# A change to a kernel

A Trainium2 kernel in Tile. Each change is traced through the code before it is run; then its result is given, and at the end why.

## The inputs

From the reference program:

~~~python
kernel_name = 'mk_adj_preln_d2_adj_512_f85b59'
def setup_inputs(seed: int = 0):
    np.random.seed(seed)
    _w = jnp.asarray
    def _rec_inputs():
        import jax
        import jax.numpy as jnp
        _gk = jax.random.key(seed)
        x = -0.0003929 + 0.9999 * jax.random.normal(jax.random.fold_in(_gk, 1), (128, 128, 512), jnp.float32)
        _w = (1.0 + jnp.arange(128, dtype=jnp.float32)) ** -0.5
        _w = _w / _w.mean()
        _pij = jnp.clip(0.0625 * _w[:, None] * _w[None, :], 0.0, 1.0)
        _a = jax.random.uniform(jax.random.fold_in(_gk, 2), (128, 128)) < _pij
        _a = jnp.logical_or(_a, jnp.swapaxes(_a, -1, -2))
        _a = jnp.logical_or(_a, jnp.eye(128, dtype=bool))
        _af = _a.astype(jnp.float32)
        _af = _af * jax.random.uniform(jax.random.fold_in(_gk, 3), (128, 128), jnp.float32, 0.05, 1)
        adj = _af
        return x, adj
    x, adj = _rec_inputs()
    def _L0_gnn_setup():
        import jax, jax.numpy as jnp
        import numpy as np
        B, N, F_IN, F_OUT = (16, 2048, 512, 512)
        key = jax.random.key(seed)
        k1, k2, k3 = jax.random.split(key, 3)
        x = jax.random.normal(k1, (B, N, F_IN), dtype=jnp.float32)
        adj = jax.random.uniform(k2, (N, N), dtype=jnp.float32)
        bound = np.sqrt(6.0 / F_OUT)
        weight = jax.random.uniform(k3, (F_IN, F_OUT), dtype=jnp.float32, minval=-bound, maxval=bound)
        bias = jnp.zeros((F_OUT,), dtype=jnp.float32)
        return {'x': x, 'adj': adj, 'weight': weight, 'bias': bias}
    _L0_gnn_all = _L0_gnn_setup()
    _L0_gnn_in = {k: v for k, v in _L0_gnn_all.items() if k in ('weight', 'bias', )}
    del _L0_gnn_all
    def _L1_gnn_setup():
        import jax, jax.numpy as jnp
        import numpy as np
        B, N, D, H = (4, 2048, 512, 8)
        HD = D // H
        key = jax.random.key(seed)
        ks = jax.random.split(key, 10)
        x = jax.random.normal(ks[0], (B, N, D), dtype=jnp.float32)
        adj = (jax.random.uniform(ks[1], (N, N)) < 0.1).astype(jnp.float32)
        s = 1.0 / np.sqrt(D)
        Wq = jax.random.normal(ks[2], (D, D), dtype=jnp.float32) * s
        Wk = jax.random.normal(ks[3], (D, D), dtype=jnp.float32) * s
        Wv = jax.random.normal(ks[4], (D, D), dtype=jnp.float32) * s
        Wo = jax.random.normal(ks[5], (D, D), dtype=jnp.float32) * s
        bq = jnp.zeros((D,), jnp.float32)
        bk = jnp.zeros((D,), jnp.float32)
        bv = jnp.zeros((D,), jnp.float32)
        bo = jnp.zeros((D,), jnp.float32)
        return {'x': x, 'adj': adj, 'Wq': Wq, 'bq': bq, 'Wk': Wk, 'bk': bk, 'Wv': Wv, 'bv': bv, 'Wo': Wo, 'bo': bo}
    _L1_gnn_all = _L1_gnn_setup()
    _L1_gnn_in = {k: v for k, v in _L1_gnn_all.items() if k in ('Wq', 'bq', 'Wk', 'bk', 'Wv', 'bv', 'Wo', 'bo', )}
    del _L1_gnn_all
    return {
        "x": x,
        "adj": adj,
        "L0_gnn_weight": _L0_gnn_in["weight"],
        "L0_gnn_bias": _L0_gnn_in["bias"],
        "L1_gnn_Wq": _L1_gnn_in["Wq"],
        "L1_gnn_bq": _L1_gnn_in["bq"],
        "L1_gnn_Wk": _L1_gnn_in["Wk"],
        "L1_gnn_bk": _L1_gnn_in["bk"],
        "L1_gnn_Wv": _L1_gnn_in["Wv"],
        "L1_gnn_bv": _L1_gnn_in["bv"],
        "L1_gnn_Wo": _L1_gnn_in["Wo"],
        "L1_gnn_bo": _L1_gnn_in["bo"],
    }
~~~

## The kernel

This version passes the check below.

~~~python
from contextlib import ExitStack
import concourse.bass as bass
import concourse.tile as tile
from concourse import mybir
from concourse.masks import make_identity
from concourse._compat import with_exitstack
F32 = mybir.dt.float32
AF = mybir.ActivationFunctionType
ALU = mybir.AluOpType
AX = mybir.AxisListType
EPS = 1e-5
NEG = 1e9
A11, A12, S1, A22, S2, S3, S4 = range(7)
W11, W21, W22, T1, T2, T3, T4 = range(7)
PRODUCTS = ((A11, W11), (A12, W21), (S1, T1), (S2, T2), (A22, T4), (S3, T3), (S4, W22))
@with_exitstack
def kernel_body(
    ctx: ExitStack,
    tc: tile.TileContext,
    x: bass.AP,
    adj: bass.AP,
    w0: bass.AP,
    b0: bass.AP,
    wq: bass.AP,
    bq: bass.AP,
    wk: bass.AP,
    bk: bass.AP,
    wv: bass.AP,
    bv: bass.AP,
    wo: bass.AP,
    bo: bass.AP,
    out: bass.AP,
):
    nc = tc.nc
    B, N, D = x.shape
    P = 128
    H = 8
    HD = D // H
    NC = D // P
    GB = 4
    NG = B // GB
    SCALE = HD ** -0.5
    const = ctx.enter_context(tc.tile_pool(name="const", bufs=1))
    xp = ctx.enter_context(tc.tile_pool(name="xp", bufs=8))
    hp = ctx.enter_context(tc.tile_pool(name="hp", bufs=3))
    op = ctx.enter_context(tc.tile_pool(name="op", bufs=1))
    qp = ctx.enter_context(tc.tile_pool(name="qp", bufs=1))
    ap = ctx.enter_context(tc.tile_pool(name="ap", bufs=3))
    tp = ctx.enter_context(tc.tile_pool(name="tp", bufs=2))
    sp = ctx.enter_context(tc.tile_pool(name="sp", bufs=6))
    ps_c = ctx.enter_context(tc.tile_pool(name="ps_c", bufs=4, space=bass.MemoryType.PSUM))
    ps_t = ctx.enter_context(tc.tile_pool(name="ps_t", bufs=2, space=bass.MemoryType.PSUM))
    ps_s = ctx.enter_context(tc.tile_pool(name="ps_s", bufs=1, space=bass.MemoryType.PSUM))
    def small_bank(name):
        return ps_t.tile([P, 512], F32, tag="bank", name=name)
    adj_sb = const.tile([P, N], F32, name="adj_sb")
    nc.sync.dma_start(adj_sb, adj)
    xts = {}
    def load_x(g):
        for half in range(2):
            t = xp.tile([P, 2, D], F32, tag="xt", name=f"xt_{g}_{half}")
            b = g * GB + 2 * half
            nc.sync.dma_start(t, x[b : b + 2].rearrange("b n f -> n b f"))
            xts[g, half] = t
    load_x(0)
    w_sb = {}
    w12 = {}
    def load_w(name, w):
        t = const.tile([P, 7, 2, 256], F32, name=f"w_{name}")
        u = hp.tile([P, 2, 256], F32, tag="h", name=f"w12_{name}")
        q = w.rearrange("(k c p) (o f) -> k o p c f", p=P, c=2, f=256)
        nc.scalar.dma_start(t[:, W11], q[0, 0])
        nc.scalar.dma_start(u, q[0, 1])
        nc.scalar.dma_start(t[:, W22], q[1, 1])
        nc.scalar.dma_start(t[:, W21], q[1, 0])
        w_sb[name], w12[name] = t, u
    def combine_w(name):
        t, u = w_sb[name], w12[name]
        nc.vector.tensor_tensor(t[:, T1], u, t[:, W11], ALU.subtract)
        nc.vector.tensor_tensor(t[:, T2], t[:, W22], t[:, T1], ALU.subtract)
        nc.vector.tensor_tensor(t[:, T3], t[:, W22], u, ALU.subtract)
        nc.vector.tensor_tensor(t[:, T4], t[:, W21], t[:, T2], ALU.subtract)
    def load_b(name, b):
        t = const.tile([P, D], F32, name=f"b_{name}")
        nc.scalar.dma_start(t, b.partition_broadcast(P))
        return t
    load_w("0", w0)
    b0_bc = load_b("0", b0)
    ident = const.tile([P, P], F32, name="ident")
    make_identity(nc, ident)
    mhalf = const.tile([P, 2], F32, name="mhalf")
    nc.vector.memset(mhalf, -0.5)
    deg = const.tile([P, 1], F32, name="deg")
    nc.vector.tensor_reduce(deg, adj_sb, AX.X, ALU.add)
    pos = const.tile([P, 1], F32, name="pos")
    nc.vector.tensor_scalar(pos, deg, 0.0, None, ALU.is_gt)
    degc = const.tile([P, 1], F32, name="degc")
    nc.vector.tensor_scalar(degc, deg, 1.1754944e-38, None, ALU.max)
    dis = const.tile([P, 1], F32, name="dis")
    nc.gpsimd.tensor_tensor(dis, degc, mhalf[:, 0:1], ALU.pow)
    disz = const.tile([P, 1], F32, name="disz")
    nc.vector.tensor_tensor(disz, dis, pos, ALU.mult)
    an = const.tile([P, N], F32, name="an")
    nc.vector.tensor_scalar(an, adj_sb, disz, None, ALU.mult)
    pt_an = small_bank("pt_an")
    nc.tensor.transpose(pt_an[:, :N], an, ident)
    ant = const.tile([P, N], F32, name="ant")
    nc.vector.tensor_scalar(ant, pt_an[:, :N], disz, None, ALU.mult)
    msk = const.tile([P, N], F32, name="msk")
    nc.vector.tensor_scalar(msk, adj_sb, 1.0, NEG, ALU.subtract, ALU.mult)
    combine_w("0")
    def norm_scale_shift(src, name):
        st = sp.tile([P, 2, 6], F32, tag="st", name=f"st_{name}")
        mv = sp.tile([P, 2, 2], F32, tag="mv", name=f"mv_{name}")
        for j in range(2):
            nc.vector.bn_stats(st[:, j, :], src[:, j, :])
            nc.vector.bn_aggr(mv[:, j, :], st[:, j, :])
        ve = sp.tile([P, 2], F32, tag="ve", name=f"ve_{name}")
        nc.vector.tensor_scalar(ve, mv[:, :, 1], EPS, None, ALU.add)
        rs = sp.tile([P, 2], F32, tag="rs", name=f"rs_{name}")
        nc.gpsimd.tensor_tensor(rs, ve, mhalf, ALU.pow)
        nb = sp.tile([P, 2], F32, tag="nb", name=f"nb_{name}")
        nc.vector.scalar_tensor_tensor(nb, mv[:, :, 0], -1.0, rs, ALU.mult, ALU.mult)
        return rs, nb
    def normalised(src, j, scale_shift, name):
        rs, nb = scale_shift
        h = hp.tile([P, D], F32, tag="h", name=name)
        nc.scalar.activation(h, src[:, j, :], AF.Relu, bias=nb[:, j : j + 1], scale=rs[:, j : j + 1])
        return h
    def add_bias(t, bias):
        nc.gpsimd.tensor_tensor(t, t, bias.unsqueeze(1).to_broadcast([P, 2, D]), ALU.add)
    def operands(name):
        return op.tile([P, 7, 2, 2, P], F32, tag=f"op_{name[0]}", name=f"op_{name}")
    def blocks_of(t, b):
        half, j = divmod(b, 2)
        return t[:, 2 * half : 2 * half + 2, :, j, :]
    def combine_a(t):
        nc.vector.tensor_tensor(t[:, S3], t[:, A11], t[:, S1], ALU.subtract)
        nc.vector.tensor_tensor(t[:, S1], t[:, S1], t[:, A22], ALU.add)
        nc.vector.tensor_tensor(t[:, S2], t[:, S1], t[:, A11], ALU.subtract)
        nc.vector.tensor_tensor(t[:, S4], t[:, A12], t[:, S2], ALU.subtract)
    def products(bank, a, w, n, first, weights_stay):
        i, k = PRODUCTS[n]
        for c in range(2):
            for r in range(2):
                if weights_stay:
                    lhsT, rhs = w[:, k, c, r * P : (r + 1) * P], a[:, i, c].rearrange("p j n -> p (j n)")
                else:
                    lhsT, rhs = a[:, i, c, r, :], w[:, k, c, :]
                nc.tensor.matmul(
                    bank[:, r, :],
                    lhsT,
                    rhs,
                    start=first and c == 0 and r == 0,
                    stop=True,
                    skip_group_check=True,
                )
    def projection(name, a, w, first_read, second_read, weights_stay):
        banks = {}
        def step(n):
            def bank(key):
                if key not in banks:
                    banks[key] = ps_c.tile([P, 2, 256], F32, tag="chain", name=f"c{key}_{name}")
                return banks[key]
            key = "abdacad"[n]
            fresh = key not in banks
            t = bank(key)
            products(t, a(), w_sb[w], n, fresh, weights_stay)
            if n == 0:
                first_read((0, 0), t)
            elif n == 1:
                second_read((0, 0), t)
            elif n == 2:
                first_read((1, 1), t)
            elif n == 3:
                first_read((0, 1), t)
            elif n == 4:
                first_read((1, 0), t)
            elif n == 5:
                second_read((1, 0), t)
                second_read((1, 1), t)
            else:
                second_read((0, 1), t)
        return [lambda n=n: step(n) for n in range(7)]
    scale1, op_a, op_h, op_o = {}, {}, {}, {}
    def ln1(g, half):
        scale1[g, half] = norm_scale_shift(xts[g, half], f"1_{g}_{half}")
    def gcn_mix(g, b):
        half, j = divmod(b, 2)
        if b == 0:
            op_a[g] = operands(f"a_{g}")
        h = normalised(xts[g, half], j, scale1[g, half], f"h_{g}_{b}")
        pa = small_bank(f"pa_{g}_{b}")
        for c in range(NC):
            nc.tensor.matmul(pa[:, c * P : (c + 1) * P], h[:, c * P : (c + 1) * P], ant, start=True, stop=True)
        nc.vector.tensor_copy(blocks_of(op_a[g], b), pa.rearrange("p (y c n) -> p y c n", y=2, c=2))
        if j == 1:
            add_bias(xts[g, half], b0_bc)
        if b == GB - 1:
            combine_a(op_a[g])
    def residual_reads(g):
        def read(block, bank):
            half, y = block
            t = xts[g, half][:, :, y * 256 : (y + 1) * 256]
            nc.vector.tensor_tensor(t, bank, t, ALU.add)
        return read
    def gcn_weight(g):
        read = residual_reads(g)
        return projection(f"w_{g}", lambda: op_a[g], "0", read, read, False)
    h2s = {}
    def ln2(g, half):
        t = xts[g, half]
        s = norm_scale_shift(t, f"2_{g}_{half}")
        h2s[g, half] = s
    def transpose_h(g, b):
        half, j = divmod(b, 2)
        if b == 0:
            op_h[g] = operands(f"h_{g}")
        h2 = normalised(xts[g, half], j, h2s[g, half], f"h2_{g}_{b}")
        pt = small_bank(f"pt_{g}_{b}")
        for c in range(NC):
            nc.tensor.transpose(pt[:, c * P : (c + 1) * P], h2[:, c * P : (c + 1) * P], ident)
        nc.scalar.copy(blocks_of(op_h[g], b), pt.rearrange("p (y c n) -> p y c n", y=2, c=2))
        if j == 1:
            add_bias(xts[g, half], bo_bc)
        if b == GB - 1:
            combine_a(op_h[g])
    qs, ks, vs = {}, {}, {}
    def qk(g, i):
        nm, store = (("q", qs), ("k", ks))[i]
        def region(block):
            half, y = block
            return store[g][:, 2 * y : 2 * y + 2, half * 256 : (half + 1) * 256]
        def first_read(block, bank):
            if g not in store:
                store[g] = qp.tile([P, NC, GB * P], F32, tag=nm, name=f"{nm}_{g}")
            dst = region(block)
            for r in range(2):
                oc = 2 * block[1] + r
                nc.scalar.activation(
                    dst[:, r, :], bank[:, r, :], AF.Identity, bias=bqk[:, i, oc : oc + 1], scale=1.0
                )
        def second_read(block, bank):
            dst = region(block)
            nc.vector.tensor_tensor(dst, bank, dst, ALU.add)
        return projection(f"{nm}_{g}", lambda: op_h[g], nm, first_read, second_read, True)
    def values(g):
        def region(block):
            half, y = block
            return vs[g][:, 2 * half : 2 * half + 2, y * 256 : (y + 1) * 256]
        def first_read(block, bank):
            if g not in vs:
                vs[g] = qp.tile([P, GB, D], F32, tag="v", name=f"v_{g}")
            nc.scalar.copy(region(block), bank)
        def second_read(block, bank):
            dst = region(block)
            nc.vector.tensor_tensor(dst, bank, dst, ALU.add)
        return projection(f"v_{g}", lambda: op_h[g], "v", first_read, second_read, False)
    atts, aTs = {}, {}
    def scores(g, b):
        cols = slice(b * P, (b + 1) * P)
        pss = ps_s.tile([P, 2, NC, P], F32, tag="pss", name=f"pss_{g}_{b}")
        for c in range(NC):
            for p in range(2):
                rows = slice(p * HD, (p + 1) * HD)
                nc.tensor.matmul(pss[:, p, c, :], qs[g][rows, c, cols], ks[g][rows, c, cols], start=True, stop=True)
        att = ap.tile([P, H, P], F32, tag="att", name=f"att_{g}_{b}")
        nc.vector.scalar_tensor_tensor(
            att,
            pss.rearrange("q p c k -> q (p c) k"),
            SCALE,
            msk.unsqueeze(1).to_broadcast([P, H, P]),
            ALU.mult,
            ALU.add,
        )
        nmx = sp.tile([P, H], F32, tag="nmx", name=f"nmx_{g}_{b}")
        nc.vector.tensor_reduce(nmx, att, AX.X, ALU.max, negate=True)
        sm = sp.tile([P, H], F32, tag="sm", name=f"sm_{g}_{b}")
        for h in range(H):
            nc.scalar.activation(
                att[:, h, :], att[:, h, :], AF.Exp, bias=nmx[:, h : h + 1], scale=1.0, accum_out=sm[:, h : h + 1]
            )
        rsm = sp.tile([P, H], F32, tag="rsm", name=f"rsm_{g}_{b}")
        nc.vector.reciprocal(rsm, sm)
        nc.gpsimd.tensor_tensor(att, att, rsm.unsqueeze(2).to_broadcast([P, H, P]), ALU.mult)
        atts[g, b] = att
    def transpose_att(g, b):
        att = atts.pop((g, b))
        aT = tp.tile([P, H, P], F32, tag="aT", name=f"aT_{g}_{b}")
        for p in range(2):
            pt = small_bank(f"paT_{g}_{b}_{p}")
            for c in range(NC):
                nc.tensor.transpose(pt[:, c * P : (c + 1) * P], att[:, p * NC + c, :], ident)
            dst = aT[:, p * NC : (p + 1) * NC, :].rearrange("k c q -> k (c q)")
            if p == 0:
                nc.scalar.copy(dst, pt)
            else:
                nc.vector.tensor_copy(dst, pt)
        aTs[g, b] = aT
    def attend(g, b):
        if b == 0:
            op_o[g] = operands(f"o_{g}")
        aT = aTs.pop((g, b))
        po = small_bank(f"po_{g}_{b}")
        for c in range(NC):
            for p in range(2):
                h = 2 * c + p
                nc.tensor.matmul(
                    po[p * HD : (p + 1) * HD, c * P : (c + 1) * P],
                    vs[g][:, b, h * HD : (h + 1) * HD],
                    aT[:, p * NC + c, :],
                    start=True,
                    stop=True,
                )
        nc.scalar.copy(blocks_of(op_o[g], b), po.rearrange("p (y c n) -> p y c n", y=2, c=2))
        if b == GB - 1:
            combine_a(op_o[g])
    def attention_out(g):
        read = residual_reads(g)
        return projection(f"y_{g}", lambda: op_o[g], "o", read, read, False)
    def store(g):
        for half in range(2):
            b = g * GB + 2 * half
            nc.sync.dma_start(out[b : b + 2].rearrange("b n f -> n b f"), xts.pop((g, half)))
    def small(t, place):
        n, a, p = t + 1, t, t - 1
        return {
            "W0": [(attend, p, 0)],
            "W1": [(transpose_h, a, 2)],
            "W2": [(transpose_att, p, 2)],
            "W3": [(transpose_h, a, 3)],
            "W4": [(attend, p, 1)],
            "W6": [(transpose_att, p, 3)],
            "Q0": [(attend, p, 2), (ln2, n, 0)],
            "Q1": [(ln2, n, 1), (ln1, n + 1, 0)],
            "Q2": [(ln1, n + 1, 1)],
            "Q3": [(attend, p, 3)],
            "K0": [(gcn_mix, n + 1, 0)],
            "K2": [(gcn_mix, n + 1, 1)],
            "K4": [(gcn_mix, n + 1, 2)],
            "K6": [(gcn_mix, n + 1, 3)],
            "V1": [(scores, a, 0)],
            "V5": [(scores, a, 1)],
            "Y1": [(transpose_att, a, 0)],
            "Y2": [(scores, a, 2)],
            "Y3": [(transpose_h, n, 0)],
            "Y5": [(transpose_att, a, 1), (transpose_h, n, 1)],
            "Y6": [(scores, a, 3)],
        }.get(place, [])
    def steps(t, place):
        for f, g, *rest in small(t, place):
            if 0 <= g < NG:
                f(g, *rest)
    with tc.manual_schedule(engines={mybir.EngineType.PE}):
        ln1(0, 0)
        ln1(0, 1)
        for b in range(GB):
            gcn_mix(0, b)
        for name, w in (("q", wq), ("k", wk), ("v", wv), ("o", wo)):
            load_w(name, w)
            if name == "q":
                bqk = const.tile([P, 2, NC], F32, name="bqk")
                with nc.allow_non_contiguous_dma(reason="two bias vectors, once"):
                    nc.scalar.dma_start(bqk[:, 0, :], bq.rearrange("(c p) -> p c", p=P))
                    nc.scalar.dma_start(bqk[:, 1, :], bk.rearrange("(c p) -> p c", p=P))
            if name == "o":
                bo_bc = load_b("o", bo)
                bv_c = const.tile([P, NC], F32, name="bv_c")
                with nc.allow_non_contiguous_dma(reason="one bias vector, once"):
                    nc.scalar.dma_start(bv_c, bv.rearrange("(c p) -> p c", p=P))
                bvb = hp.tile([P, NC, P], F32, tag="h", name="bvb")
                nc.vector.tensor_copy(bvb, bv_c.unsqueeze(2).to_broadcast([P, NC, P]))
                pb = small_bank("pb")
                t, u = w_sb["o"], w12["o"]
                for y, rows in enumerate(((t[:, W11], t[:, W21]), (u, t[:, W22]))):
                    for c in range(NC):
                        nc.tensor.matmul(
                            pb[:, y * 256 : (y + 1) * 256],
                            bvb[:, c, :],
                            rows[c // 2][:, c % 2, :],
                            start=(c == 0),
                            stop=(c == NC - 1),
                        )
                nc.vector.tensor_tensor(bo_bc, pb, bo_bc, ALU.add)
            combine_w(name)
        for t in range(-1, NG + 1):
            if 0 <= t + 2 < NG:
                load_x(t + 2)
            for kind, g, seven in (
                ("W", t + 1, gcn_weight),
                ("Q", t, lambda g: qk(g, 0)),
                ("K", t, lambda g: qk(g, 1)),
                ("V", t, values),
                ("Y", t - 1, attention_out),
            ):
                dense = seven(g) if 0 <= g < NG else [None] * 7
                for n in range(7):
                    steps(t, f"{kind}{n}")
                    if dense[n] is not None:
                        dense[n]()
            if 0 <= t - 1 < NG:
                store(t - 1)
_INS = [
    "x",
    "adj",
    "L0_gnn_weight",
    "L0_gnn_bias",
    "L1_gnn_Wq",
    "L1_gnn_bq",
    "L1_gnn_Wk",
    "L1_gnn_bk",
    "L1_gnn_Wv",
    "L1_gnn_bv",
    "L1_gnn_Wo",
    "L1_gnn_bo",
]
_OUTS = [((128, 128, 512), "float32")]
def kernel(**inputs):
    import numpy as _np
    import concourse.bacc as _bacc
    import concourse.tile as _tile
    from concourse import mybir as _mybir
    from concourse.bass_utils import run_bass_kernel_spmd as _run
    nc = _bacc.Bacc("TRN2", target_bir_lowering=False, num_devices=1)
    arrays, args = {}, []
    for name in _INS:
        a = _np.ascontiguousarray(inputs[name])
        arrays[f"in_{name}_dram"] = a
        args.append(nc.dram_tensor(f"in_{name}_dram", a.shape, _mybir.dt.from_np(a.dtype), kind="ExternalInput").ap())
    for i, (shape, dtype) in enumerate(_OUTS):
        dt = _mybir.dt.from_np(_np.dtype(dtype))
        args.append(nc.dram_tensor(f"out_{i}_dram", shape, dt, kind="ExternalOutput").ap())
    with _tile.TileContext(nc) as tc:
        kernel_body(tc, *args)
    r = _run(nc, [arrays], core_ids=[0])
    got = tuple(r.results[0][f"out_{i}_dram"] for i in range(len(_OUTS)))
    return got[0]
~~~

## The check

Each version is built for the chip and then run in the instruction-level simulator with its race detector on. The run must end, and the outputs must be finite and agree with the reference within bounds. A version can fail by a data race, a semaphore race, a deadlock, NaN or inf, wrong values, a read of memory that it has not written, or a refusal by the build. The simulator fills memory that was never written with NaN and refuses most reads of bytes that still belong to an earlier tile. Tile gives a tile its slot at its first write; tiles of one tag take their slots in the order in which the code first writes them, while other ready work may be reordered; a deadlock over slots is found when the kernel is built.

## Change 1, to the kernel above

~~~diff
--- before.py
+++ after.py
@@ -62,53 +62,80 @@
             b = g * GB + 2 * half
             nc.sync.dma_start(t, x[b : b + 2].rearrange("b n f -> n b f"))
             xts[g, half] = t
+    w_sb, w12 = {}, {}
+    def load_w(name, w, spare):
+        t = const.tile([P, 7, 2, 256], F32, name=f"w_{name}")
+        q = w.rearrange("(k c p) (o f) -> k o p c f", p=P, c=2, f=256)
+        nc.sync.dma_start(t[:, W11], q[0, 0])
+        nc.sync.dma_start(t[:, W21], q[1, 0])
+        nc.sync.dma_start(spare, q[0, 1])
+        nc.sync.dma_start(t[:, W22], q[1, 1])
+        w_sb[name], w12[name] = t, spare
+    def load_b(name, b):
+        t = const.tile([P, D], F32, name=f"b_{name}")
+        nc.sync.dma_start(t, b.partition_broadcast(P))
+        return t
+    spare = [ap.tile([P, 2, 2, 256], F32, tag="att", name=f"w12_{i}") for i in range(3)]
     load_x(0)
-    w_sb = {}
-    w12 = {}
-    def load_w(name, w):
-        t = const.tile([P, 7, 2, 256], F32, name=f"w_{name}")
-        u = hp.tile([P, 2, 256], F32, tag="h", name=f"w12_{name}")
-        q = w.rearrange("(k c p) (o f) -> k o p c f", p=P, c=2, f=256)
-        nc.scalar.dma_start(t[:, W11], q[0, 0])
-        nc.scalar.dma_start(u, q[0, 1])
-        nc.scalar.dma_start(t[:, W22], q[1, 1])
-        nc.scalar.dma_start(t[:, W21], q[1, 0])
-        w_sb[name], w12[name] = t, u
+    load_w("0", w0, spare[0][:, 0])
+    b0_bc = load_b("0", b0)
+    load_x(1)
+    load_w("q", wq, spare[1][:, 0])
+    bqk = const.tile([P, 2, NC], F32, name="bqk")
+    with nc.allow_non_contiguous_dma(reason="two bias vectors, once"):
+        nc.sync.dma_start(bqk[:, 0, :], bq.rearrange("(c p) -> p c", p=P))
+        nc.sync.dma_start(bqk[:, 1, :], bk.rearrange("(c p) -> p c", p=P))
+    load_w("k", wk, spare[1][:, 1])
+    load_w("o", wo, spare[2][:, 0])
+    bo_bc = load_b("o", bo)
+    bv_c = const.tile([P, NC], F32, name="bv_c")
+    with nc.allow_non_contiguous_dma(reason="one bias vector, once"):
+        nc.sync.dma_start(bv_c, bv.rearrange("(c p) -> p c", p=P))
+    load_w("v", wv, spare[2][:, 1])
+    ident = const.tile([P, P], F32, name="ident")
+    mhalf = const.tile([P, 2], F32, name="mhalf")
+    ant = const.tile([P, N], F32, name="ant")
+    msk = const.tile([P, N], F32, name="msk")
+    def constants():
+        make_identity(nc, ident)
+        nc.vector.memset(mhalf, -0.5)
+        deg = const.tile([P, 1], F32, name="deg")
+        nc.vector.tensor_reduce(deg, adj_sb, AX.X, ALU.add)
+        degc = const.tile([P, 1], F32, name="degc")
+        nc.vector.tensor_scalar(degc, deg, 1.1754944e-38, None, ALU.max)
+        dis = const.tile([P, 1], F32, name="dis")
+        nc.gpsimd.tensor_tensor(dis, degc, mhalf[:, 0:1], ALU.pow)
+        pos = const.tile([P, 1], F32, name="pos")
+        nc.vector.tensor_scalar(pos, deg, 0.0, None, ALU.is_gt)
+        nc.vector.tensor_scalar(msk, adj_sb, 1.0, NEG, ALU.subtract, ALU.mult)
+        disz = const.tile([P, 1], F32, name="disz")
+        nc.vector.tensor_tensor(disz, dis, pos, ALU.mult)
+        an = const.tile([P, N], F32, name="an")
+        nc.vector.tensor_scalar(an, adj_sb, disz, None, ALU.mult)
+        pt_an = small_bank("pt_an")
+        nc.tensor.transpose(pt_an[:, :N], an, ident)
+        nc.vector.tensor_scalar(ant, pt_an[:, :N], disz, None, ALU.mult)
     def combine_w(name):
         t, u = w_sb[name], w12[name]
         nc.vector.tensor_tensor(t[:, T1], u, t[:, W11], ALU.subtract)
         nc.vector.tensor_tensor(t[:, T2], t[:, W22], t[:, T1], ALU.subtract)
+        nc.vector.tensor_tensor(t[:, T4], t[:, W21], t[:, T2], ALU.subtract)
         nc.vector.tensor_tensor(t[:, T3], t[:, W22], u, ALU.subtract)
-        nc.vector.tensor_tensor(t[:, T4], t[:, W21], t[:, T2], ALU.subtract)
-    def load_b(name, b):
-        t = const.tile([P, D], F32, name=f"b_{name}")
-        nc.scalar.dma_start(t, b.partition_broadcast(P))
-        return t
-    load_w("0", w0)
-    b0_bc = load_b("0", b0)
-    ident = const.tile([P, P], F32, name="ident")
-    make_identity(nc, ident)
-    mhalf = const.tile([P, 2], F32, name="mhalf")
-    nc.vector.memset(mhalf, -0.5)
-    deg = const.tile([P, 1], F32, name="deg")
-    nc.vector.tensor_reduce(deg, adj_sb, AX.X, ALU.add)
-    pos = const.tile([P, 1], F32, name="pos")
-    nc.vector.tensor_scalar(pos, deg, 0.0, None, ALU.is_gt)
-    degc = const.tile([P, 1], F32, name="degc")
-    nc.vector.tensor_scalar(degc, deg, 1.1754944e-38, None, ALU.max)
-    dis = const.tile([P, 1], F32, name="dis")
-    nc.gpsimd.tensor_tensor(dis, degc, mhalf[:, 0:1], ALU.pow)
-    disz = const.tile([P, 1], F32, name="disz")
-    nc.vector.tensor_tensor(disz, dis, pos, ALU.mult)
-    an = const.tile([P, N], F32, name="an")
-    nc.vector.tensor_scalar(an, adj_sb, disz, None, ALU.mult)
-    pt_an = small_bank("pt_an")
-    nc.tensor.transpose(pt_an[:, :N], an, ident)
-    ant = const.tile([P, N], F32, name="ant")
-    nc.vector.tensor_scalar(ant, pt_an[:, :N], disz, None, ALU.mult)
-    msk = const.tile([P, N], F32, name="msk")
-    nc.vector.tensor_scalar(msk, adj_sb, 1.0, NEG, ALU.subtract, ALU.mult)
-    combine_w("0")
+    def output_bias():
+        bvb = hp.tile([P, NC, P], F32, tag="h", name="bvb")
+        nc.vector.tensor_copy(bvb, bv_c.unsqueeze(2).to_broadcast([P, NC, P]))
+        pb = small_bank("pb")
+        t, u = w_sb["o"], w12["o"]
+        for y, rows in enumerate(((t[:, W11], t[:, W21]), (u, t[:, W22]))):
+            for c in range(NC):
+                nc.tensor.matmul(
+                    pb[:, y * 256 : (y + 1) * 256],
+                    bvb[:, c, :],
+                    rows[c // 2][:, c % 2, :],
+                    start=(c == 0),
+                    stop=(c == NC - 1),
+                )
+        nc.vector.tensor_tensor(bo_bc, pb, bo_bc, ALU.add)
     def norm_scale_shift(src, name):
         st = sp.tile([P, 2, 6], F32, tag="st", name=f"st_{name}")
         mv = sp.tile([P, 2, 2], F32, tag="mv", name=f"mv_{name}")
@@ -129,16 +156,16 @@
         return h
     def add_bias(t, bias):
         nc.gpsimd.tensor_tensor(t, t, bias.unsqueeze(1).to_broadcast([P, 2, D]), ALU.add)
-    def operands(name):
-        return op.tile([P, 7, 2, 2, P], F32, tag=f"op_{name[0]}", name=f"op_{name}")
+    def operands(tag, name):
+        return op.tile([P, 7, 2, 2, P], F32, tag=tag, name=name)
     def blocks_of(t, b):
         half, j = divmod(b, 2)
         return t[:, 2 * half : 2 * half + 2, :, j, :]
-    def combine_a(t):
-        nc.vector.tensor_tensor(t[:, S3], t[:, A11], t[:, S1], ALU.subtract)
-        nc.vector.tensor_tensor(t[:, S1], t[:, S1], t[:, A22], ALU.add)
-        nc.vector.tensor_tensor(t[:, S2], t[:, S1], t[:, A11], ALU.subtract)
-        nc.vector.tensor_tensor(t[:, S4], t[:, A12], t[:, S2], ALU.subtract)
+    def combine_a(engine, t):
+        engine.tensor_tensor(t[:, S3], t[:, A11], t[:, S1], ALU.subtract)
+        engine.tensor_tensor(t[:, S1], t[:, S1], t[:, A22], ALU.add)
+        engine.tensor_tensor(t[:, S2], t[:, S1], t[:, A11], ALU.subtract)
+        engine.tensor_tensor(t[:, S4], t[:, A12], t[:, S2], ALU.subtract)
     def products(bank, a, w, n, first, weights_stay):
         i, k = PRODUCTS[n]
         for c in range(2):
@@ -188,16 +215,16 @@
     def gcn_mix(g, b):
         half, j = divmod(b, 2)
         if b == 0:
-            op_a[g] = operands(f"a_{g}")
+            op_a[g] = operands("op_o" if g == 1 else "op_a", f"op_a_{g}")
         h = normalised(xts[g, half], j, scale1[g, half], f"h_{g}_{b}")
         pa = small_bank(f"pa_{g}_{b}")
         for c in range(NC):
             nc.tensor.matmul(pa[:, c * P : (c + 1) * P], h[:, c * P : (c + 1) * P], ant, start=True, stop=True)
-        nc.vector.tensor_copy(blocks_of(op_a[g], b), pa.rearrange("p (y c n) -> p y c n", y=2, c=2))
+        nc.scalar.copy(blocks_of(op_a[g], b), pa.rearrange("p (y c n) -> p y c n", y=2, c=2))
         if j == 1:
             add_bias(xts[g, half], b0_bc)
         if b == GB - 1:
-            combine_a(op_a[g])
+            combine_a(nc.vector if g < 2 else nc.gpsimd, op_a[g])
     def residual_reads(g):
         def read(block, bank):
             half, y = block
@@ -215,7 +242,7 @@
     def transpose_h(g, b):
         half, j = divmod(b, 2)
         if b == 0:
-            op_h[g] = operands(f"h_{g}")
+            op_h[g] = operands("op_h", f"op_h_{g}")
         h2 = normalised(xts[g, half], j, h2s[g, half], f"h2_{g}_{b}")
         pt = small_bank(f"pt_{g}_{b}")
         for c in range(NC):
@@ -224,7 +251,7 @@
         if j == 1:
             add_bias(xts[g, half], bo_bc)
         if b == GB - 1:
-            combine_a(op_h[g])
+            combine_a(nc.vector, op_h[g])
     qs, ks, vs = {}, {}, {}
     def qk(g, i):
         nm, store = (("q", qs), ("k", ks))[i]
@@ -297,9 +324,12 @@
             else:
                 nc.vector.tensor_copy(dst, pt)
         aTs[g, b] = aT
-    def attend(g, b):
+    def attend(g, b0):
+        for b in (b0, b0 + 1):
+            attend_one(g, b)
+    def attend_one(g, b):
         if b == 0:
-            op_o[g] = operands(f"o_{g}")
+            op_o[g] = operands("op_a" if g == NG - 1 else "op_o", f"op_o_{g}")
         aT = aTs.pop((g, b))
         po = small_bank(f"po_{g}_{b}")
         for c in range(NC):
@@ -314,90 +344,84 @@
                 )
         nc.scalar.copy(blocks_of(op_o[g], b), po.rearrange("p (y c n) -> p y c n", y=2, c=2))
         if b == GB - 1:
-            combine_a(op_o[g])
+            combine_a(nc.vector if g == NG - 1 else nc.gpsimd, op_o[g])
     def attention_out(g):
         read = residual_reads(g)
         return projection(f"y_{g}", lambda: op_o[g], "o", read, read, False)
     def store(g):
-        for half in range(2):
+        for half in (1, 0):
             b = g * GB + 2 * half
             nc.sync.dma_start(out[b : b + 2].rearrange("b n f -> n b f"), xts.pop((g, half)))
-    def small(t, place):
-        n, a, p = t + 1, t, t - 1
-        return {
-            "W0": [(attend, p, 0)],
-            "W1": [(transpose_h, a, 2)],
-            "W2": [(transpose_att, p, 2)],
-            "W3": [(transpose_h, a, 3)],
-            "W4": [(attend, p, 1)],
-            "W6": [(transpose_att, p, 3)],
-            "Q0": [(attend, p, 2), (ln2, n, 0)],
-            "Q1": [(ln2, n, 1), (ln1, n + 1, 0)],
-            "Q2": [(ln1, n + 1, 1)],
-            "Q3": [(attend, p, 3)],
-            "K0": [(gcn_mix, n + 1, 0)],
-            "K2": [(gcn_mix, n + 1, 1)],
-            "K4": [(gcn_mix, n + 1, 2)],
-            "K6": [(gcn_mix, n + 1, 3)],
-            "V1": [(scores, a, 0)],
-            "V5": [(scores, a, 1)],
-            "Y1": [(transpose_att, a, 0)],
-            "Y2": [(scores, a, 2)],
-            "Y3": [(transpose_h, n, 0)],
-            "Y5": [(transpose_att, a, 1), (transpose_h, n, 1)],
-            "Y6": [(scores, a, 3)],
-        }.get(place, [])
+    plan = {}
+    def at(slot, place, f, *args):
+        plan.setdefault((slot, place), []).append((f, *args))
+    for g in range(NG):
+        last = g == NG - 1
+        if g == 1:
+            for half in range(2):
+                at(-1, "W0", ln1, g, half)
+            for b in range(GB):
+                at(-1, ("W1", "W2", "W4", "W5")[b], gcn_mix, g, b)
+        elif g > 1:
+            at(g - 2, "Q1", ln1, g, 0)
+            at(g - 2, "Q2", ln1, g, 1)
+            for b in range(GB):
+                at(g - 2, ("K0", "K2", "K4", "K6")[b], gcn_mix, g, b)
+        at(g - 1, "Q0", ln2, g, 0)
+        at(g - 1, "Q0", ln2, g, 1)
+        for b in range(GB):
+            at(*((g, ("W3", "W4", "W5", "W6")[b]) if g == 0 else (g - (b < 2), ("Y2", "Y4", "W0", "W3")[b])), transpose_h, g, b)
+        for b in range(GB):
+            if b == 3 and not last:
+                at(g + 1, "W2", scores, g, b)
+                at(g + 1, "W2", attend, g, 0)
+                at(g + 1, "V0", attend, g, 2)
+            else:
+                at(g, ("V0", "V3", "V5", "Y2")[b] if last else ("V0", "V5", "Y3")[b], scores, g, b)
+        if last:
+            for b in range(3):
+                at(g, ("Y1", "Y3", "Y6")[b], transpose_att, g, b)
+            at(g, "Y5", attend, g, 0)
+            at(g + 1, "W0", transpose_att, g, 3)
+            at(g + 1, "W0", attend, g, 2)
+        else:
+            for b in range(GB):
+                at(g + b // 2, ("Y1", "Y5", "W4", "Q3")[b], transpose_att, g, b)
     def steps(t, place):
-        for f, g, *rest in small(t, place):
-            if 0 <= g < NG:
-                f(g, *rest)
+        for f, *args in plan.get((t, place), ()):
+            f(*args)
     with tc.manual_schedule(engines={mybir.EngineType.PE}):
-        ln1(0, 0)
-        ln1(0, 1)
-        for b in range(GB):
-            gcn_mix(0, b)
-        for name, w in (("q", wq), ("k", wk), ("v", wv), ("o", wo)):
-            load_w(name, w)
-            if name == "q":
-                bqk = const.tile([P, 2, NC], F32, name="bqk")
-                with nc.allow_non_contiguous_dma(reason="two bias vectors, once"):
-                    nc.scalar.dma_start(bqk[:, 0, :], bq.rearrange("(c p) -> p c", p=P))
-                    nc.scalar.dma_start(bqk[:, 1, :], bk.rearrange("(c p) -> p c", p=P))
-            if name == "o":
-                bo_bc = load_b("o", bo)
-                bv_c = const.tile([P, NC], F32, name="bv_c")
-                with nc.allow_non_contiguous_dma(reason="one bias vector, once"):
-                    nc.scalar.dma_start(bv_c, bv.rearrange("(c p) -> p c", p=P))
-                bvb = hp.tile([P, NC, P], F32, tag="h", name="bvb")
-                nc.vector.tensor_copy(bvb, bv_c.unsqueeze(2).to_broadcast([P, NC, P]))
-                pb = small_bank("pb")
-                t, u = w_sb["o"], w12["o"]
-                for y, rows in enumerate(((t[:, W11], t[:, W21]), (u, t[:, W22]))):
-                    for c in range(NC):
-                        nc.tensor.matmul(
-                            pb[:, y * 256 : (y + 1) * 256],
-                            bvb[:, c, :],
-                            rows[c // 2][:, c % 2, :],
-                            start=(c == 0),
-                            stop=(c == NC - 1),
-                        )
-                nc.vector.tensor_tensor(bo_bc, pb, bo_bc, ALU.add)
-            combine_w(name)
+        with tc.manual_schedule(
+            engines={mybir.EngineType.DVE, mybir.EngineType.Activation, mybir.EngineType.Pool}
+        ):
+            constants()
+            ln1(0, 0)
+            gcn_mix(0, 0)
+            gcn_mix(0, 1)
+            ln1(0, 1)
+            combine_w("0")
+            gcn_mix(0, 2)
+            gcn_mix(0, 3)
         for t in range(-1, NG + 1):
-            if 0 <= t + 2 < NG:
+            if 2 <= t + 2 < NG:
                 load_x(t + 2)
-            for kind, g, seven in (
+            for kind, g, dense_of in (
                 ("W", t + 1, gcn_weight),
                 ("Q", t, lambda g: qk(g, 0)),
                 ("K", t, lambda g: qk(g, 1)),
                 ("V", t, values),
                 ("Y", t - 1, attention_out),
             ):
-                dense = seven(g) if 0 <= g < NG else [None] * 7
+                dense = dense_of(g) if 0 <= g < NG else [None] * 7
                 for n in range(7):
                     steps(t, f"{kind}{n}")
                     if dense[n] is not None:
                         dense[n]()
+                if (t, kind) == (-1, "W"):
+                    combine_w("q")
+                    output_bias()
+                    for name in "kvo":
+                        combine_w(name)
             if 0 <= t - 1 < NG:
                 store(t - 1)
 _INS = [
~~~

### Trace

1. The diff in order.
 - Hunk 1: all weight and bias loads move to `nc.sync`. W12 goes to halves of three `spare` tiles of tag `att`, `load_x(1)` comes early, and `constants()` and `output_bias()` become functions. In `combine_w`, T4 now comes before T3.
 - Hunk 2: `operands(tag, name)` and `combine_a(engine, t)`.
 - `gcn_mix`: `op_a_1` uses tag `op_o`, the copy is on ScalarE, and the combine is on Pool for g≥2.
 - `transpose_h`: spelling only.
 - `attend`: two batches per call, `op_o_31` uses tag `op_a`, and the combine is on Pool except for g=31.
 - `store`: halves in order 1, 0.
 - `small` becomes the table `plan`. The start-up moves into a nested `manual_schedule`, and the `load_x` bound changes.

2. Spare tiles. `[P, 2, 2, 256]` is 1024 fp32, 4096 bytes, the same as `att` `[P, H, P]`; `ap` has bufs=3, so all three fit with no growth. W12 lands as: "0" in spare[0][:,0], q and k in the halves of spare[1], o and v in the halves of spare[2]. Nothing touches spare[0][:,1]. Does any score tile come before the last reader? The readers are `combine_w` and `output_bias`, all traced by the end of W at t=-1. The first `att` tile is `scores(0,0)` at t=0, V0. The order holds.

3. W12 layout. `q[0, 1]` has shape [p, c, f] = [128, 2, 256], and `spare[i][:, h]` is [128, 2, 256]. In `output_bias`, `rows[c // 2][:, c % 2, :]` gives [128, 256]. T4 = W21 − T2 does not read T3, so the swap changes nothing. `bvb` is another `h` tile of 2048 bytes, and its PSUM groups are opened one after the other: y=0 closes at c=3 before y=1 starts.

4. Names and first writes. `ident`, `mhalf`, `ant` and `msk` are bound outside and only written inside `constants()`, without rebinding. `mhalf` is set before the `pow` that reads it. `pt_an` is transposed after `ident` and `an`. `bo_bc` gets its DMA, then the `output_bias` add at t=-1, and is first read in `transpose_h(0,1)` at t=0, W4. `bqk` is loaded before Q at t=0. `b0` as a parameter of `attend` is local, so the bias AP is untouched.

5. x tiles. xp has 8 slots, four groups. Groups 0 and 1 load at the start. The bound `2 <= t + 2` skips t=-1, so group 1 is not loaded twice. At t=2, group 4 needs group 0's slots, whose store was traced at the end of t=1. At t=29, group 31 loads and group 27's slots were stored at the end of t=28. The reversed half order in `store` pops each key once.

6. Start-up in program order. Pool: identity, `dis`, `rs` of (0,0), the `add_bias` after mix b=1, `rs` of (0,1), then the last `add_bias`. DVE: constants, statistics, `combine_w("0")`, then `combine_a` of `op_a_0`. Is there a cycle among in-order engines? Each instruction reads only results written earlier in the text: `disz` follows `dis`, `nb` follows `rs`, each ScalarE copy follows its matmuls. So these reads close none. The second `manual_schedule` is nested inside the PE one; no printed line shows how the builder treats nesting.

7. Tag `op_a`/`op_o`, bufs=1. `op_a_0` is written at start-up and read by W at t=-1. `op_a_1` is written in slot `op_o` at t=-1, W1 to W5, and read by W at t=0. `op_o_0` starts at t=1, W2, after those reads. `op_a_2` starts at t=0, K0, after W at t=-1. Middle trip g=10: `op_a_10` is written at t=8, K0 to K6, after W at t=8 read `op_a_9`; `op_o_10` starts at t=11, W2, after Y at t=10 read `op_o_9`. Last: `op_a_31` is read by W at t=30; `op_o_31` takes `op_a` at t=31, Y5, while Y at t=31 reads `op_o_30` in the other slot. No overlap.

8. `op_h`. g=0: b 0 to 3 at t=0, W3 to W6, after `ln2(0,·)` at t=-1, Q0. g=10: b 0,1 at t=9, Y2 and Y4, after V at t=9 finished with `op_h_9`; b 2,3 at t=10, W0 and W3, before Q at t=10. Residual writes for group 10 end with W6 at t=9, before `ln2(10,·)` at Q0.

9. Attention, middle g=10. Scores at t=10: V0, V5, Y3; b=3 at t=11, W2, before Q0 at t=11 opens `q_11`. Transposes: Y1, Y5, then t=11 W4 and Q3. `attend(10,0)` at t=11, W2 has aT 0 and 1. `attend(10,2)` at t=11, V0 has aT 2 and 3. Could `v_11` displace `v_10`? `steps` runs before `dense[n]()`, so both attends precede the first V write. V0 also has `scores(11,0)`, appended in a later g iteration and so after the attend. At most two aT tiles are live, which matches bufs=2; live `att` tiles stay within three.

10. Last group. Scores at t=31: V0, V3, V5, giving three `att` tiles. Y1 transposes b=0 and frees one before `scores(31,3)` at Y2. Y3 makes aT 1, Y5 attends 0 and 1, Y6 makes aT 2. At t=32, W0 transposes b=3, then attends 2 and 3; Y at t=32 follows. The loop reaches t=32, so the entry runs. At t=31 W is empty, yet `steps` still calls `scores(30,3)` and `attend(30,0)`.

11. Statistics tiles, bufs=6. At t, `ln2(t+1)` makes two and `ln1(t+2)` makes two. The `ln2` pair is last read at t+1, W3 and the `ln1` pair in K, so four are live. At t=-1 only g=1's `ln1` runs at W0, then `ln2(0)`. Within the count.

12. Engine legality. `combine_a` on Pool has only SBUF operands; the Trainium skill's PSUM page bars Pool only from PSUM. `nc.scalar.copy` reads PSUM `pa` and writes fp32 SBUF, which ScalarE may do. The in-place S1 update names identical ranges. Accesses between DVE, ScalarE and Pool go through tracked tiles, so their waits are generated. All arithmetic stays fp32 with the same Strassen terms.

13. Weighing. Code order is itself a valid slot order for every tag traced, so no deadlock or stale read follows. The riskiest new access is `v_{g+1}`'s first write against `attend(g,2)` in the same place, closed by `steps(t, f"{kind}{n}")` preceding `dense[n]()`. The cross-tag reuse of `op_o` by `op_a_1` closes by W at t=0 against W2 at t=1. What remains is the nested `manual_schedule`. The forecast is a pass.

Verdict before the run: it passes the check (chance of passing: 86 in 100).

### Result

The version passed the check.

## Why change 1 passed

A near version deadlocked:

~~~text
DeadlockException: Deadlock detected!
Tile op_o_31_17343 (needed by I-17353, InstTensorCopy from kernel.py::345) is waiting for a slot of tag 'op_o' of pool 'op' (bufs=1); all of that tag's slots are held by op_o_30_16973.
Tile paT_31_2_0_17371 (needed by I-17372, InstMatmult from kernel.py::320) is waiting for a slot of tag 'bank' of pool 'ps_t' (bufs=2); all of that tag's slots are held by po_31_0_17344, po_31_1_17354.
If the tiles on a line above must be live at the same time, raise bufs= for their tag or give some of them another tag.
  line 457, in kernel: with _tile.TileContext(nc) as tc:
~~~

From that version to this one:

~~~diff
--- before.py
+++ after.py
@@ -330,5 +330,5 @@
     def attend_one(g, b):
         if b == 0:
-            op_o[g] = operands("op_o", f"op_o_{g}")
+            op_o[g] = operands("op_a" if g == NG - 1 else "op_o", f"op_o_{g}")
         aT = aTs.pop((g, b))
         po = small_bank(f"po_{g}_{b}")
~~~

The tightest place is the last group. `at(g, "Y5", attend, g, 0)` writes `op_o_31` at t=31, while projection Y is still reading `op_o_30`. Its seventh product, S4 with W22, is issued only after Y6's `steps` call.

In the near version both tiles use tag `op_o`, with bufs=1. The copies of `po_31_0` and `po_31_1` wait for `op_o_30`, so these two tiles keep both `bank` slots. `transpose_att(31, 2)` at Y6 needs `paT_31_2_0` and finds no bank. PE is in manual order, so the remaining reads of `op_o_30` sit behind that transpose and the cycle closes. The message names both waits and their holders; the PE ordering link comes from the code.

Here `operands("op_a" if g == NG - 1 else "op_o", f"op_o_{g}")` uses the other slot. Its previous tile, `op_a_31`, is last read by W at t=30, earlier in PE order. The copies can therefore run and the banks come free. The rule, from code and message together: a tile's first write must not wait on reads queued, on a manually ordered engine, behind work that needs what the writer holds.

On a chip. No chip run of this version is shown, and a pass in the simulator leaves that open.

The trace in hindsight. The forecast was right. Step 7 decided it: `op_o_31` takes `op_a` while Y reads `op_o_30`. One step is partly false. Step 11 says "The `ln2` pair is last read at t+1, W3"; for group 0, `ln2` runs at t=-1 and its last reader, `transpose_h(0,3)`, is at t=0, W6. Six slots still suffice.

Step 13's "so no deadlock" covers only "every tag traced"; the two `bank` slots, part of the near version's cycle, were never counted against PE order, and it ranked the tail below the V0 and start-up reuses. Step 6 left nesting of `manual_schedule` open; the pass settles that it builds.

To carry over. When a schedule moves a write of a bufs=1 tile ahead of the previous tile's last read, follow the PSUM banks its producer holds through the manual PE order, especially in the last group where the placement differs.
